# Redistributing TensorE semaphore waits in the fast edge pipeline and dropping its fences

A Trainium2 kernel in raw Bass, reviewed for correctness before it was run.

## The reference

~~~python
import numpy as np
import jax
import jax.numpy as jnp
def _softmax(x, axis=-1):
    return jax.nn.softmax(x, axis=axis)
def _gelu(x):
    return jax.nn.gelu(x, approximate=True)
def _silu(x):
    return jax.nn.silu(x)
def _sigmoid(x):
    return jax.nn.sigmoid(x)
def _layernorm(x, axis=-1, eps=1e-05):
    m = jnp.mean(x, axis=axis, keepdims=True)
    v = jnp.var(x, axis=axis, keepdims=True)
    return (x - m) / jnp.sqrt(v + eps)
def _scatter_add(tgt, idx, src, axis=0):
    return tgt.at[idx].add(src)
def _segment_sum(src, seg, n):
    return jax.ops.segment_sum(src, seg, n)
kernel_name = 'mk_gnn_resnorm_d1_gnn_r32_07449a'
def setup_inputs(seed: int=0):
    np.random.seed(seed)
    _w = jnp.asarray
    def _rec_inputs():
        import jax
        import jax.numpy as jnp
        _gk = jax.random.key(seed)
        x = -0.0003713 + 1 * jax.random.normal(jax.random.fold_in(_gk, 1), (3125, 128), jnp.float32)
        src = jax.random.randint(jax.random.fold_in(_gk, 2), (50000,), 0, 3125, jnp.int32)
        dst = jnp.minimum((3125 * jax.random.uniform(jax.random.fold_in(_gk, 3), (50000,)) ** 2.0).astype(jnp.int32), 99999)
        _o = jnp.argsort(dst, stable=True)
        src = src[_o]
        dst = dst[_o]
        edge_attr_4 = 0.000669165 + 0.999965 * jax.random.normal(jax.random.fold_in(_gk, 11), (50000, 4), jnp.float32)
        return (x, src, dst, edge_attr_4)
    x, src, dst, edge_attr_4 = _rec_inputs()
    def _L0_gnn_setup():
        import jax, jax.numpy as jnp
        import numpy as np
        N_NODES = 3125
        N_EDGES = 18750
        D = 128
        H = 256
        RAW = 4
        STEPS = 4
        EPS = 1e-05
        def _swish(v):
            return v * jax.nn.sigmoid(v)
        def _layernorm(v, g, b):
            m = jnp.mean(v, axis=-1, keepdims=True)
            var = jnp.var(v, axis=-1, keepdims=True)
            return (v - m) * jax.lax.rsqrt(var + EPS) * g + b
        key = jax.random.key(seed)
        ks = jax.random.split(key, 16)
        def w(k, shape, fan_in):
            return jax.random.normal(k, shape, dtype=jnp.float32) / np.sqrt(fan_in)
        x = jax.random.normal(ks[0], (N_NODES, D), dtype=jnp.float32)
        edge_index = jax.random.randint(ks[1], (2, N_EDGES), 0, N_NODES, dtype=jnp.int32)
        edge_attr_raw = jax.random.normal(ks[2], (N_EDGES, RAW), dtype=jnp.float32)
        return {'x': x, 'edge_index': edge_index, 'edge_attr_raw': edge_attr_raw, 'enc_W': w(ks[3], (RAW, D), RAW), 'enc_b': jnp.zeros((D,), jnp.float32), 'eW1': w(ks[4], (3 * D, H), 3 * D), 'eb1': jnp.zeros((H,), jnp.float32), 'eW2': w(ks[5], (H, D), H), 'eb2': jnp.zeros((D,), jnp.float32), 'eg': jnp.ones((D,), jnp.float32), 'ebeta': jnp.zeros((D,), jnp.float32), 'nW1': w(ks[6], (2 * D, H), 2 * D), 'nb1': jnp.zeros((H,), jnp.float32), 'nW2': w(ks[7], (H, D), H), 'nb2': jnp.zeros((D,), jnp.float32), 'ng': jnp.ones((D,), jnp.float32), 'nbeta': jnp.zeros((D,), jnp.float32)}
    _L0_gnn_all = _L0_gnn_setup()
    _L0_gnn_in = {k: v for k, v in _L0_gnn_all.items() if k in ('enc_W', 'enc_b', 'eW1', 'eb1', 'eW2', 'eb2', 'eg', 'ebeta', 'nW1', 'nb1', 'nW2', 'nb2', 'ng', 'nbeta')}
    del _L0_gnn_all
    return {'x': x, 'src': src, 'dst': dst, 'edge_attr_4': edge_attr_4, 'L0_gnn_enc_W': _L0_gnn_in['enc_W'], 'L0_gnn_enc_b': _L0_gnn_in['enc_b'], 'L0_gnn_eW1': _L0_gnn_in['eW1'], 'L0_gnn_eb1': _L0_gnn_in['eb1'], 'L0_gnn_eW2': _L0_gnn_in['eW2'], 'L0_gnn_eb2': _L0_gnn_in['eb2'], 'L0_gnn_eg': _L0_gnn_in['eg'], 'L0_gnn_ebeta': _L0_gnn_in['ebeta'], 'L0_gnn_nW1': _L0_gnn_in['nW1'], 'L0_gnn_nb1': _L0_gnn_in['nb1'], 'L0_gnn_nW2': _L0_gnn_in['nW2'], 'L0_gnn_nb2': _L0_gnn_in['nb2'], 'L0_gnn_ng': _L0_gnn_in['ng'], 'L0_gnn_nbeta': _L0_gnn_in['nbeta']}
def reference(x, src, dst, edge_attr_4, L0_gnn_enc_W, L0_gnn_enc_b, L0_gnn_eW1, L0_gnn_eb1, L0_gnn_eW2, L0_gnn_eb2, L0_gnn_eg, L0_gnn_ebeta, L0_gnn_nW1, L0_gnn_nb1, L0_gnn_nW2, L0_gnn_nb2, L0_gnn_ng, L0_gnn_nbeta):
    import jax
    import jax.numpy as jnp
    def _L0_gnn_ref(x, edge_index, edge_attr_raw, enc_W, enc_b, eW1, eb1, eW2, eb2, eg, ebeta, nW1, nb1, nW2, nb2, ng, nbeta):
        import jax, jax.numpy as jnp
        import numpy as np
        N_NODES = 3125
        N_EDGES = 18750
        D = 128
        H = 256
        RAW = 4
        STEPS = 4
        EPS = 1e-05
        def _swish(v):
            return v * jax.nn.sigmoid(v)
        def _layernorm(v, g, b):
            m = jnp.mean(v, axis=-1, keepdims=True)
            var = jnp.var(v, axis=-1, keepdims=True)
            return (v - m) * jax.lax.rsqrt(var + EPS) * g + b
        src = edge_index[0]
        dst = edge_index[1]
        edge_attr = _swish(edge_attr_raw @ enc_W + enc_b)
        for _ in range(STEPS):
            e_in = jnp.concatenate([edge_attr, x[src], x[dst]], axis=-1)
            e_upd = _layernorm(_swish(e_in @ eW1 + eb1) @ eW2 + eb2, eg, ebeta)
            edge_attr = edge_attr + e_upd
            agg = jax.ops.segment_sum(edge_attr, dst, num_segments=N_NODES)
            n_in = jnp.concatenate([x, agg], axis=-1)
            x = x + _layernorm(_swish(n_in @ nW1 + nb1) @ nW2 + nb2, ng, nbeta)
        return x
    edge_index = jnp.stack([src, dst])
    x = _layernorm(x + _L0_gnn_ref(x, edge_index, edge_attr_4, L0_gnn_enc_W, L0_gnn_enc_b, L0_gnn_eW1, L0_gnn_eb1, L0_gnn_eW2, L0_gnn_eb2, L0_gnn_eg, L0_gnn_ebeta, L0_gnn_nW1, L0_gnn_nb1, L0_gnn_nW2, L0_gnn_nb2, L0_gnn_ng, L0_gnn_nbeta), axis=-1)
    return x
_drawn_inputs = setup_inputs
def setup_inputs(seed=0):
    import zlib
    import numpy as np
    out = dict(_drawn_inputs(seed))
    spreads = {'L0_gnn_enc_b': (0.0, 0.1),
     'L0_gnn_eb1': (0.0, 0.1),
     'L0_gnn_eb2': (0.0, 0.1),
     'L0_gnn_eg': (1.0, 0.2),
     'L0_gnn_ebeta': (0.0, 0.1),
     'L0_gnn_nb1': (0.0, 0.738),
     'L0_gnn_nb2': (0.0, 0.487),
     'L0_gnn_ng': (1.0, 0.2),
     'L0_gnn_nbeta': (0.0, 0.1)}
    factors = {}
    for name, (base, spread) in spreads.items():
        noise = np.random.default_rng([zlib.crc32(name.encode()), seed]).standard_normal(out[name].shape)
        drawn = base * np.exp(spread * noise) if base else spread * noise
        out[name] = jnp.asarray(drawn.astype(out[name].dtype))
    for name, factor in factors.items():
        out[name] = (out[name] * factor).astype(out[name].dtype)
    return out
~~~

## The kernel before

This version passed the check below.

Parts that the change does not touch are left out, as marked.

~~~python
from contextlib import ExitStack
import concourse.bass as bass
from concourse import mybir
F32, F16, F8, I32 = mybir.dt.float32, mybir.dt.float16, mybir.dt.float8e4, mybir.dt.int32
ALU = mybir.AluOpType
ACT = mybir.ActivationFunctionType
AX = mybir.AxisListType
ds = bass.ds
P = 128
N, E = 3125, 50000
D, H, RAW, STEPS, EPS = 128, 256, 4, 4, 1e-5
TPG = 4
GE = TPG * P
G1 = -(-E // GE)
NT = -(-N // P)
NPAD = NT * P
G2 = (E + NT * (GE - 1)) // GE
G2 += G2 % 2
LAST = E - (G1 - 1) * GE
CH = 5
NCH = NT // CH
CW = CH * P
EP, EC = 125, 400
R = 4
R8 = 8
RE = 8
HOLD = 2
R12 = 12
LAG = 4
EARLY = 4
SHIFTS = (16, 24, 32, 40, 48)
HALF_N = P // 2
HALF_E = GE // 2
SORT = 15616
SCRATCH = SORT + GE * 12
ARENA = SCRATCH + 5440
RSQRT_SEED = float(0x5F3759DF)
NEWTON = 3
NEWTON_OPS = 2 + 3 * NEWTON
def build_program(nc, attr_t, x_in, src_in, dst_in, attr_in, enc_W, enc_b, eW1, eb1, eW2, eb2, eg, ebeta,
                  nW1, nb1, nW2, nb2, ng, nbeta, out):
    ctx = ExitStack()
    with ctx:
        def sb(name, shape, dt):
            return ctx.enter_context(nc.sbuf_tensor(name, shape, dt))
        def sem(name):
            return ctx.enter_context(nc.semaphore(name))
        def dram(name, shape, dt):
            return nc.dram_tensor(name, shape, dt, kind="Internal").ap()
# ... lines 50 to 199 left out
        psum = ctx.enter_context(nc.psum_tensor("psum", [P, 8, 512], F32))
# ... lines 201 to 216 left out
        SU = Sems("setup")
        GS = Sems("general")
        Z = Sems("init")
        ES = Sems("edge")
        ND = Sems("node")
# ... lines 222 to 224 left out
        def later(i):
            return not (isinstance(i, int) and i == 0)
        def fence(eng):
            eng.sem_inc(fenced, 1)
        def newton(dve, v, y, tmp, chain, base, a=0, b=NEWTON_OPS):
# ... lines 230 to 290 left out
        NW = 16 * (18 + 2 * TPG)
# ... lines 292 to 544 left out
        class Groups:
            U = R
            def __init__(self, S, lo, hi):
                self.S, self.lo, self.hi = S, lo, hi
            def loop(self, eng, body, back, ahead):
                U = self.U
# ... lines 551 to 566 left out
        class Init:
# ... lines 568 to 570 left out
            def count(self, g):
                return g + 1
            def ring(self, g):
                return 16 * (g // R + 1)
            def sp(self, sp):
                S, here, count, ring = self.S, self.here, self.count, self.ring
                def load(g):
# ... lines 578 to 580 left out
                    if g - R in here:
                        sp.wait_ge(S("oht"), count(g - R))
                        sp.wait_ge(S("atT"), count(g - R))
                    sp.dma_start(at_in[k][:, 0:TPG * RAW].rearrange("p (t w) -> p t w", t=TPG),
                                 attr_p[g * GE:(g + 1) * GE, :].rearrange("(t p) w -> p t w", t=TPG)).then_inc(S(f"at{k}"), 16)
                    sp.dma_start(rel_b[k], rel_rows[g:g + 1, :].rearrange("a e -> (a e)").partition_broadcast(P)).then_inc(S(f"rb{k}"), 16)
                def store_matrices(g):
                    if g not in here:
                        return
                    sp.wait_ge(S("oht"), count(g))
                    sp.wait_ge(S("oh"), count(g))
                    sp.dma_start(matrices[g, :, :], both0[g % R]).then_inc(S(f"oh{g % R}"), 16)
                def store_state(g):
                    if g not in here:
# ... lines 595 to 610 left out
                for j in range(R):
                    g = max(x for x in here if x % R == j)
                    sp.wait_ge(S(f"st{j}"), ring(g))
                    sp.wait_ge(S(f"oh{j}"), ring(g))
                for j in range(2):
                    if self.tiles:
                        sp.wait_ge(S(f"tab{j}"), 16 * len(range(j, NT, 2)))
                sp.wait_ge(S("deg"), self.hi)
            def pe(self, pe):
                S, here, count, ring = self.S, self.here, self.count, self.ring
                def turn(g):
                    if g not in here:
                        return
                    pe.wait_ge(S(f"at{g % R}"), ring(g))
                    if g - 2 in here:
                        pe.wait_ge(S("atlo"), count(g - 2))
# ... lines 627 to 635 left out
                def counts(g):
                    if g not in here:
                        return
                    pe.wait_ge(S("oh"), count(g))
                    if g - 2 in here:
                        pe.wait_ge(S("deg"), count(g - 2))
# ... lines 642 to 671 left out
            def act(self, act):
# ... lines 673 to 689 left out
                def high(g):
# ... lines 691 to 694 left out
                    if g - R in here:
                        act.wait_ge(S(f"st{k}"), ring(g - R))
                    act.copy(st0[k][:, 0, :], e0[k]).then_inc(S("hi"), 1)
                def nodes_turned(t):
# ... lines 699 to 725 left out
            def dve(self, dve):
                S, here, count, ring = self.S, self.here, self.count, self.ring
                def matrices_of(g):
# ... lines 729 to 731 left out
                    if g - R in here:
                        dve.wait_ge(S(f"oh{k}"), ring(g - R))
                        dve.wait_ge(S("degm"), count(g - R))
                    dve.tensor_tensor(oh0[k].rearrange("p (t n) -> p t n", t=TPG),
                                      node_iota[:, :].unsqueeze(1).to_broadcast([P, TPG, P]),
                                      rel_all[:, :, g:g + 1].to_broadcast([P, TPG, P]), ALU.is_equal, saturate=False).then_inc(S("oh"), 1)
                    dve.wait_ge(S(f"rb{k}"), ring(g))
                    dve.tensor_scalar(oht0[k], rel_b[k], part_cmp[:, :], None, ALU.is_equal, saturate=False).then_inc(S("oht"), 1)
                def add_counts(g):
                    if g not in here:
# ... lines 742 to 775 left out
        class Edge(Groups):
            U = R8
# ... lines 778 to 780 left out
            def last_step(self, s):
                return isinstance(s, int) and s == STEPS - 1
            def ring(self, s, i, off, r=R):
                return s * len(range(off % r, self.per_step, r)) + i * (self.U // r) + off // r + 1
            def gathered(self, s, g):
# ... lines 786 to 795 left out
            def sp(self, sp, s):
                S = self.S
                c = lambda g: s * self.per_step + g + 1
                here = range(self.lo, self.hi)
                def load(g):
# ... lines 801 to 807 left out
                    if g - R in here:
                        sp.wait_ge(S("h"), c(g - R))
                    sp.dma_start(oht[k].bitcast(F32), matrices[g, :, GE // 4:GE // 2]).then_inc(S(f"q{k}"), 16)
                    w = sp.value_load(win[0:1, g:g + 1], min_val=0, max_val=N - P)
                    for part in range(2):
                        sp.dma_start(q_win[k][:, part * H:(part + 1) * H],
                                     q_table[ds(w, P), part * H:(part + 1) * H]).then_inc(S(f"q{k}"), 16)
                def load_sum(g):
# ... lines 816 to 818 left out
                    if g - R in here:
                        sp.wait_ge(S("sum"), c(g - R))
                    sp.dma_start(oh[k].bitcast(F32), matrices[g, :, 0:GE // 4]).then_inc(S(f"oh{k}"), 16)
                def store(g):
                    if g not in here or s == STEPS - 1:
# ... lines 824 to 831 left out
                if s < STEPS - 1:
                    for j in range(R):
                        g = max(x for x in here if x % R == j)
                        sp.wait_ge(S(f"out{j}"), 16 * self.ring(s, 0, g))
                sp.wait_ge(S("added"), c(self.hi - 1))
                fence(sp)
            def pool(self, pool, s):
                S = self.S
# ... lines 840 to 850 left out
            def pe_parts(self, pe, s):
                S, U = self.S, self.U
                c = lambda i, off: s * self.per_step + U * i + off + 1
                def turn(i, off):
                    if not self.has(i, off):
                        return
                    k8 = off % R8
                    pe.wait_ge(S(f"st{k8}"), 16 * self.ring(s, i, off, R8))
                    if self.has(i, off - 1):
                        pe.wait_ge(S("eT"), c(i, off - 1))
                    for p in range(2):
                        for t in range(TPG):
# ... lines 863 to 865 left out
                def hidden(i, off):
                    if not self.has(i, off):
                        return
                    k, k2 = off % R, off % 2
                    pe.wait_ge(S(f"q{k}"), 48 * self.ring(s, i, off))
                    if self.has(i, off - 2):
                        pe.wait_ge(S("hl"), c(i, off - 2))
                    fence(pe)
                    for half in range(2):
# ... lines 875 to 884 left out
                    x.then_inc(S("src"), 1)
                    pe.wait_ge(S("eT"), c(i, off))
                    for half in range(2):
                        cols = slice(half * D, (half + 1) * D)
# ... lines 889 to 892 left out
                def output(i, off):
# ... lines 894 to 898 left out
                    pe.matmul(ps_v(k2), ones16[:, :], v_bias[:, :], start=True, stop=False, skip_group_check=True)
                    pe.wait_ge(S("hl"), c(i, off))
                    for t in range(TPG):
                        for half in range(2):
# ... lines 903 to 906 left out
                def node_sums(i, off):
# ... lines 908 to 911 left out
                    if self.has(i, off - 1):
                        pe.wait_ge(S("added"), c(i, off - 1))
                    pe.wait_ge(S(f"oh{k}"), 16 * self.ring(s, i, off))
                    fence(pe)
                    for t in range(TPG):
# ... lines 917 to 933 left out
            def act_parts(self, act, s):
                S, U = self.S, self.U
# ... lines 936 to 959 left out
                def turned(i, off):
# ... lines 961 to 964 left out
                    if self.has(i, off - 2):
                        act.wait_ge(S("h"), c(i, off - 2))
                    act.copy(eT[k2], ps_t[:, :].rearrange("c (k e) -> c k e", k=2)).then_inc(S("eT"), 1)
                def high(i, off):
                    if not self.has(i, off):
# ... lines 970 to 972 left out
                    if self.has(i, off - R):
                        act.wait_ge(S("sum"), c(i, off - R))
                        if not self.last_step(s):
                            act.wait_ge(S(f"out{k}"), 16 * self.ring(s, i, off - R))
                    act.copy(st_out[k][:, 0, :], e_new[k]).then_inc(S("eh"), 1)
                return silu, turned, squares, high
# ... lines 979 to 990 left out
            def dve_slots(self, dve, s):
                S, U = self.S, self.U
                c = lambda i, off: s * self.per_step + U * i + off + 1
                def low(i, off):
# ... lines 995 to 999 left out
                    if self.has(i, off - 2):
                        dve.wait_ge(S("v"), c(i, off - 2))
                    dve.scalar_tensor_tensor(hl[k2], ps_h(k2), 1.0, hh[k2], ALU.mult, ALU.subtract).then_inc(S("hl"), 1)
                def gains(i, off):
                    if not self.has(i, off):
# ... lines 1005 to 1021 left out
                def scale(i, off, t):
# ... lines 1023 to 1025 left out
                    if t == 0:
                        dve.wait_ge(S("newton"), self.newton_base(s, i, off) + NEWTON_OPS)
                        dve.wait_ge(S("gu"), c(i, off))
                        dve.wait_ge(S(f"st{k8}"), 16 * self.ring(s, i, off, R8))
                        if self.has(i, off - R):
                            dve.wait_ge(S("el"), c(i, off - R))
# ... lines 1032 to 1051 left out
                def add_window(i, off, w):
                    if not self.has(i, off):
                        return
                    if self.has(i, off - 1):
                        dve.wait_ge(S("added"), c(i, off - 1))
                    dve.wait_ge(S("sum"), c(i, off))
                    dve.tensor_tensor(agg[:, ds(w, P)], agg[:, ds(w, P)], ps_a[:, 0:P], ALU.add).then_inc(S("added"), 1)
                def slot(i, j):
                    w = window(i, j - LAG - 3)
                    low(i, j)
                    if j % 2:
# ... lines 1063 to 1073 left out
                        gains(i, j - 1)
                    else:
                        root(i, j - 4, 9, 10)
                        add_window(i, j - LAG - 3, w)
# ... lines 1078 to 1085 left out
                slot = self.dve_slots(dve, s)
                def body(i):
                    for j in range(self.U):
                        slot(i, j)
                self.loop(dve, body, back=LAG + 3, ahead=0)
        class Fast:
            def __init__(self, S):
                self.S = S
            def ring(self, n, r=R):
                return n // r + 1
            def gathered(self, n):
                return self.S(f"rows{n % R}"), 16 * TPG * self.ring(n)
            def newton_base(self, n):
                return n // 2 * NEWTON_OPS
            def loaded(self, n):
                return self.S(f"st{n % RE}"), 16 * (self.ring(n, RE) - self.before(n % RE, RE))
            def before(self, k, r):
                return len(range(k, G1, r))
            def input_loads(self, sp):
                def load(n):
                    k = n % R
                    if n >= R:
                        sp.wait_ge(Z("oht"), n - R + 1)
                        sp.wait_ge(Z("encm"), n - R + 1)
                    count = min(GE, E - n * GE)
                    sp.dma_start(at5[k][0:RAW, 0:count], attr_t[:, n * GE:n * GE + count]).then_inc(Z(f"at{k}"), 16)
                    sp.dma_start(rel_w[k], rel_rows[n:n + 1, :].rearrange("a e -> (a e)").partition_broadcast(P)).then_inc(Z(f"rb{k}"), 16)
                return load
            def begin_sp(self, sp):
                load = self.input_loads(sp)
                sp.wait_ge(Z("one"), R)
                for n in range(R):
                    load(n)
                for t in range(NT):
                    sp.wait_ge(Z("tab_lo"), t + 1)
                    sp.dma_start(node_tables[:, t * P:(t + 1) * P, :].rearrange("k n e -> n k e"),
                                 pq[t % R].rearrange("p k s e -> p k (s e)")).then_inc(Z(f"tab{t % R}"), 16)
                for k in range(R):
                    sp.wait_ge(Z(f"tab{k}"), 16 * len(range(k, NT, R)))
            def encoded(self, n):
                return ps_v(n % 2) if n >= 2 else psum[:, 7, :]
            def encodes(self, pe):
                def encode(n):
                    if n >= G1:
                        return
                    pe.wait_ge(Z(f"at{n % R}"), 16 * self.ring(n))
                    if n == 1:
                        pe.wait_ge(Z("enc"), n)
                    if n >= 4:
                        pe.wait_ge(self.S("gu"), n - 3)
                    pe.matmul(self.encoded(n), enc5[:, :], at5[n % R][0:RAW + 1, :],
                              start=True, stop=True, skip_group_check=True).then_inc(Z("encm"), 1)
                return encode
            def begin_pe(self, pe):
                quads = -(-NT // TPG)
                def turn(q):
                    if q >= quads:
                        return
                    if q >= 3:
                        pe.wait_ge(Z("tab_xT"), q - 2)
                    for t in range(q * TPG, min((q + 1) * TPG, NT)):
                        x = pe.transpose(psum[:, 4 + q % 3, (t % TPG) * P:(t % TPG + 1) * P], x_all[:, t, :], ident32[:, :])
                    x.then_inc(Z("tab_turn"), 1)
                def project(t):
                    pe.wait_ge(Z("tab_xT"), t // TPG + 1)
                    if t >= R:
                        pe.wait_ge(Z("tab_lo"), t - R + 1)
                    pe.matmul(psum[:, t % R, :], xT_all[:, t * P:(t + 1) * P], w_pq[:, :, :].rearrange("p k h -> p (k h)"),
                              start=True, stop=False, skip_group_check=True)
                    pe.matmul(psum[:, t % R, 0:H], ones16[:, :], p_bias[:, :], start=False, stop=True,
                              skip_group_check=True).then_inc(Z("tab_pq"), 1)
                encode = self.encodes(pe)
                turn(0)
                turn(1)
                for t in range(NT):
                    project(t)
                    if t % TPG == 0:
                        turn(t // TPG + 2)
                    if t in (2, 8):
                        encode((2, 8).index(t))
            def encode_acts(self, act):
                def silu(n):
                    if n >= G1:
                        return
                    act.wait_ge(Z("encm"), n + 1)
                    if n >= 2:
                        act.wait_ge(Z("lo"), n - 1)
                    act.activation(e0f[n % 2], self.encoded(n), ACT.Silu).then_inc(Z("enc"), 1)
                def high(n):
                    if n >= G1:
                        return
# ... lines 1177 to 1202 left out
            def first_matrices(self, dve):
                def matrices_of(n):
# ... lines 1205 to 1207 left out
                    if n >= R12:
                        dve.wait_ge(self.S("sum"), n - R12 + 1)
                        dve.wait_ge(self.S(f"oh{k}"), 16 * self.ring(n - R12))
                    dve.wait_ge(Z(f"rb{k}"), 16 * self.ring(n))
                    dve.tensor_scalar(oht[n % R12], rel_w[k], part_cmp[:, :], None, ALU.is_equal, saturate=False).then_inc(Z("oht"), 1)
                    dve.tensor_tensor(oh[n % R12].rearrange("p (t n) -> p t n", t=TPG),
                                      node_iota[:, :].unsqueeze(1).to_broadcast([P, TPG, P]),
                                      rel_all[:, :, n:n + 1].to_broadcast([P, TPG, P]), ALU.is_equal, saturate=False).then_inc(Z("oh"), 1)
                def low(n):
                    if n >= G1:
# ... lines 1218 to 1233 left out
            def sp(self, sp, s, node):
                S = self.S
                load_inputs = self.input_loads(sp)
                def store_matrices(n):
                    sp.wait_ge(Z("oh"), n + 1)
                    sp.dma_start(matrices[n, :, :], both[n % R12]).then_inc(S(f"oh{n % R}"), 16)
                def load_state(n):
                    sp.wait_ge(S("turned") if n - RE < G1 else S("new"), n - RE + 1)
                    sp.wait_ge(S(f"out{(n - G1) % R}"), 16 * self.ring(n - G1))
                    sp.dma_start(st_in[n % RE].rearrange("p k e -> p (k e)"), state[n % G1, :, :]).then_inc(S(f"st{n % RE}"), 16)
                def load_matrices(n):
                    sp.wait_ge(S("h"), n - R + 1)
                    sp.wait_ge(S("sum"), n - R12 + 1)
                    sp.dma_start(both[n % R12], matrices[n % G1, :, :]).then_inc(S(f"oh{n % R}"), 16)
                def load_rows(n):
                    k = n % R
                    if s == 0 and n >= R:
                        sp.wait_ge(S("h"), n - R + 1)
                    for h in range(2):
# ... lines 1253 to 1259 left out
                for n in range(first, first + G1 + LAG + 6):
                    if first + 3 <= n < first + G1:
                        if s:
                            load_state(n)
                            load_matrices(n)
                        elif n + 1 < G1:
                            load_inputs(n + 1)
                    if s == 0 and 3 <= n < G1 + 3:
                        store_matrices(n - 3)
                    if first <= n - LAG - 6 < first + G1 and s < STEPS - 1:
                        store(n - LAG - 6)
                    if n < first + G1:
                        load_rows(n)
                if s == 0:
                    for k in range(R):
                        sp.wait_ge(S(f"oh{k}"), 16 * self.before(k, R))
                if s < STEPS - 1:
                    for n in range(first + G1, first + G1 + 3):
                        load_state(n)
                        load_matrices(n)
                node(sp, s)
            def pool(self, pool, s):
                S = self.S
                if s:
                    for t in range(CH):
                        pool.wait_ge(ND(f"tab{t}"), 16 * NCH * s)
                else:
                    for k in range(R):
                        pool.wait_ge(Z(f"tab{k}"), 16 * len(range(k, NT, R)))
                for n in range(s * G1, (s + 1) * G1):
                    if n >= R:
                        pool.wait_ge(S("src"), n - R + 1)
                    for t in range(TPG):
                        if t == HOLD and n > R:
                            pool.wait_ge(S("v"), n - R)
                        pool.indirect_dma_start(
                            out=rows[n % R][:, t, :], out_offset=None, in_=p_table,
                            in_offset=bass.IndirectOffsetOnAxis(ap=idx_all[:, n % G1, t:t + 1], axis=0),
                        ).then_inc(S(f"rows{n % R}"), 16)
            def pe(self, pe, s, node):
                S = self.S
                first, last = s * G1, (s + 1) * G1 - 1
                def hidden(n):
                    k, k2 = n % R, n % 2
                    both_hot = oht[n % R12]
                    if s:
                        pe.wait_ge(S(f"oh{k}"), 16 * self.ring(n))
                    else:
                        pe.wait_ge(Z("oht"), n + 1)
                    pe.wait_ge(S(f"q{k}"), 32 * self.ring(n))
                    if n >= 2:
                        pe.wait_ge(S("hl"), n - 1)
                    fence(pe)
                    for half in range(2):
                        for h in range(2):
                            pe.matmul(ps_h(k2)[:, half, h * HALF_E:(h + 1) * HALF_E],
                                      q_win[k][:, h * H + half * D:h * H + half * D + D],
                                      both_hot[:, h * HALF_E:(h + 1) * HALF_E],
                                      start=h == 0, stop=False, skip_group_check=True)
                    pe.wait_ge(*self.gathered(n))
                    for t in range(TPG):
                        for half in range(2):
                            for p in range(2):
                                x = pe.matmul(ps_h(k2)[:, half, t * P:(t + 1) * P],
                                              rows[k][:, t, p * H + half * D:p * H + half * D + D], ident16[:, :],
                                              start=False, stop=False, skip_group_check=True)
                    x.then_inc(S("src"), 1)
                    if s:
                        pe.wait_ge(S("eT"), n - G1 + 1)
                    else:
                        pe.wait_ge(Z("lo"), n + 1)
                    old = eT[k2] if s else turned_in[n % RE]
                    for half in range(2):
                        cols = slice(half * D, (half + 1) * D)
                        for w, p in ((w1_hi, 0), (w1_hi, 1), (w1_lo, 0)):
                            x = pe.matmul(ps_h(k2)[:, half, :], w[:, cols], old[:, p, :],
                                          start=False, stop=w is w1_lo, skip_group_check=True)
                    x.then_inc(S("h"), 1)
                def turn(n):
                    if not first <= n <= last or s == 0:
                        return
                    pe.wait_ge(*self.loaded(n))
                    if n > G1:
                        pe.wait_ge(S("eT"), n - G1)
                    for p in range(2):
                        for t in range(TPG):
                            m = p * TPG + t
                            x = pe.transpose(ps_t[:, m * P:(m + 1) * P], st_in[n % RE][:, p, t * P:(t + 1) * P], ident16[:, :])
                    x.then_inc(S("transposed"), 1)
                def output(n):
                    k2 = n % 2
                    if s == 0 and n >= 2:
                        pe.wait_ge(S("seed"), n - 1)
                    else:
                        if n >= 2:
                            pe.wait_ge(S("gu"), n - 1)
                        if s == 0:
                            pe.wait_ge(Z("enc"), n + 3)
                        pe.matmul(ps_v(k2), ones16[:, :], v_bias[:, :], start=True, stop=False, skip_group_check=True)
                    pe.wait_ge(S("hl"), n + 1)
                    for t in range(TPG):
                        for half in range(2):
                            for h, w in ((hh, w2_hi), (hh, w2_lo), (hl, w2_hi)):
                                x = pe.matmul(ps_v(k2)[:, t * P:(t + 1) * P], h[k2][:, half, t * P:(t + 1) * P], w[:, half, :],
                                              start=False, stop=half == 1 and h is hl, skip_group_check=True)
                    x.then_inc(S("v"), 1)
                def turn_back(n):
                    if n < first or s:
                        return
                    if n:
                        pe.wait_ge(S("new"), n)
                    for t in range(TPG):
                        for p in range(2):
                            x = pe.matmul(ps_e[:, t * P:(t + 1) * P], turned_in[n % RE][:, p, t * P:(t + 1) * P], ident16[:, :],
                                          start=t == 0 and p == 0, stop=p == 1, skip_group_check=True)
                    x.then_inc(S("turned"), 1)
                def node_sums(n):
                    if n < first:
                        return
                    pe.wait_ge(S("el"), n + 1)
                    if n:
                        pe.wait_ge(S("added"), n)
                    if s == 0:
                        pe.wait_ge(Z("oh"), n + 1)
                    fence(pe)
                    for t in range(TPG if s == 0 else 0):
                        pe.matmul(ps_a[:, P:2 * P], ones16[:, :], oh[n % R12][:, t * P:(t + 1) * P],
                                  start=t == 0, stop=t == TPG - 1, skip_group_check=True)
                    for t in range(TPG):
                        for p in range(2):
                            x = pe.matmul(ps_a[:, 0:P], st_out[n % R][:, p, t * P:(t + 1) * P], oh[n % R12][:, t * P:(t + 1) * P],
                                          start=t == 0 and p == 0, stop=t == TPG - 1 and p == 1, skip_group_check=True)
                    x.then_inc(S("sum"), 1)
                chunk_hidden, node_output, node_tables_of = node.pe_parts(pe, s)
                def node_hidden(c):
                    if s == 0:
                        pe.wait_ge(SU("seeded"), c + 1)
                    chunk_hidden(c)
                encode = self.encodes(pe) if s == 0 else nothing
                if s:
                    pe.wait_ge(ND("plo"), NT * s)
                else:
                    pe.wait_ge(Z("tab_lo"), NT)
                turn(first)
                for n in range(first, last + 1):
                    hidden(n)
                    turn(n + 1)
                    if n > first:
                        output(n - 1)
                    turn_back(n - LAG)
                    node_sums(n - LAG - 3)
                    encode(n + 2)
                output(last)
                turn_back(last - 3)
                node_sums(last - 6)
                node_hidden(0)
                turn_back(last - 2)
                node_sums(last - 5)
                node_hidden(1)
                turn_back(last - 1)
                node_sums(last - 4)
                pe.wait_ge(S("gu"), last + 1)
                node_output(0, nothing)
                turn_back(last)
                node_sums(last - 3)
                node_hidden(2)
                node_sums(last - 2)
                node_output(1, nothing)
                node_sums(last - 1)
                node_hidden(3)
                node_sums(last)
                node_output(2, nothing)
                pe.wait_ge(S("added"), last + 1)
                node_tables_of(0)
                node_output(3, nothing)
# ... lines 1435 to 1440 left out
            def act(self, act, s, node):
                S = self.S
                first, last = s * G1, (s + 1) * G1 - 1
                def silu(n):
# ... lines 1445 to 1449 left out
                    act.activation(ps_h(k2), ps_h(k2), ACT.Silu).then_inc(S("h32"), 1)
                def seed(n):
                    if s or n < 2:
                        return
                    act.wait_ge(S("gu"), n - 1)
                    act.wait_ge(Z("enc"), min(n + 3, G1))
                    act.copy(ps_v(n % 2).rearrange("p (t f) -> p t f", t=TPG),
                             v_row[:, :].unsqueeze(1).to_broadcast([P, TPG, D])).then_inc(S("seed"), 1)
                def squares(n):
                    k2, pair = n % 2, n // 2 % 2
                    act.wait_ge(S("v"), n + 1)
                    if n >= 2:
                        act.wait_ge(S("sq"), n - 1)
                    if n % 2 == 0 and n >= 4:
                        act.wait_ge(S("newton"), self.newton_base(n - 4) + NEWTON_OPS)
                    for t in range(TPG):
# ... lines 1466 to 1469 left out
                def high(n):
# ... lines 1471 to 1474 left out
                    if n >= R:
                        act.wait_ge(S("sum"), n - R + 1)
                        if n - R < (STEPS - 1) * G1:
                            act.wait_ge(S(f"out{k}"), 16 * self.ring(n - R))
                    act.copy(st_out[k][:, 0, :], e_new[k]).then_inc(S("eh"), 1)
                node_hidden, node_output, node_tables_of, normalise = node.act_parts(act, s)
                def turned(n):
                    if not first <= n <= last or s == 0:
                        return
                    act.wait_ge(S("transposed"), n - G1 + 1)
                    if n - 2 >= G1:
                        act.wait_ge(S("h"), n - 1)
                    act.copy(eT[n % 2], ps_t[:, :].rearrange("c (k e) -> c k e", k=2)).then_inc(S("eT"), 1)
                encode_silu, encode_high = self.encode_acts(act) if s == 0 else (nothing, nothing)
                turned(first)
# ... lines 1490 to 1522 left out
            def dve(self, dve, s, node):
                S = self.S
# ... lines 1525 to 1527 left out
                def low(n):
# ... lines 1529 to 1533 left out
                    if n >= 2:
                        dve.wait_ge(S("v"), n - 1)
                    dve.scalar_tensor_tensor(hl[k2], ps_h(k2), 1.0, hh[k2], ALU.mult, ALU.subtract).then_inc(S("hl"), 1)
                def gains(n):
                    if not here(n):
# ... lines 1539 to 1591 left out
                def add_window(n, w):
                    if not here(n):
                        return
                    if n:
                        dve.wait_ge(S("added"), n)
                    dve.wait_ge(S("sum"), n + 1)
                    if s == 0:
                        dve.tensor_tensor(agg_deg[:, :, ds(w, P)], agg_deg[:, :, ds(w, P)],
                                          ps_a[:, 0:2 * P].rearrange("p (k f) -> p k f", k=2), ALU.add).then_inc(S("added"), 1)
                    else:
                        dve.tensor_tensor(agg[:, ds(w, P)], agg[:, ds(w, P)], ps_a[:, 0:P], ALU.add).then_inc(S("added"), 1)
                def seed_chunk(c):
                    if s:
                        return
                    dve.wait_ge(S("added"), last + 1 if c == NCH - 1 else last - LAG - 3)
                    cols = slice(c * CW, (c + 1) * CW)
                    dve.scalar_tensor_tensor(agg[:, cols], degree[:, cols], beta_sum[:, :], agg[:, cols],
# ... lines 1609 to 1673 left out
        HALF = CW // 2
        QUARTERS = [(half, m) for half in range(2) for m in range(2)]
# ... lines 1676 to 1681 left out
        class Node:
# ... lines 1683 to 1698 left out
            def sp(self, sp, s):
                S = self.S
# ... lines 1701 to 1722 left out
            def pe_parts(self, pe, s):
                S = self.S
# ... lines 1725 to 1735 left out
                def output(c, after):
# ... lines 1737 to 1741 left out
                    for t in range(CH):
                        pe.wait_ge(S("act1"), 4 * a + (2 if t < 2 else 4))
                        pe.matmul(ps_u(t), ones16[:, :], u_bias[:, :], start=True, stop=False, skip_group_check=True)
                        for k in range(2):
# ... lines 1746 to 1775 left out
            def act_parts(self, act, s):
                S = self.S
# ... lines 1778 to 1824 left out
            def dve_parts(self, dve, s):
                S = self.S
# ... lines 1827 to 1895 left out
        def general_or_not(eng, then, otherwise=lambda: None):
            with eng.If(eng.value_load(flag[0:1, 0:1], min_val=0, max_val=1) > 0):
                then()
            with eng.Else():
                eng.nop()
                otherwise()
        def step_bias(dve, s, seed=True, seeds=1):
            k = SU("bias")
            dve.tensor_tensor(beta_sum[:, :], beta_sum[:, :], beta_col[:, :], ALU.add).then_inc(k, 1)
# ... lines 1905 to 1991 left out
_INS = ['x', 'src', 'dst', 'edge_attr_4', 'L0_gnn_enc_W', 'L0_gnn_enc_b', 'L0_gnn_eW1', 'L0_gnn_eb1',
        'L0_gnn_eW2', 'L0_gnn_eb2', 'L0_gnn_eg', 'L0_gnn_ebeta', 'L0_gnn_nW1', 'L0_gnn_nb1', 'L0_gnn_nW2',
        'L0_gnn_nb2', 'L0_gnn_ng', 'L0_gnn_nbeta']
def kernel(**inputs):
# ... lines 1996 to 2001 left out
    for name in _INS:
        a = _np.ascontiguousarray(inputs[name])
        arrays[f"in_{name}"] = a
        args.append(nc.dram_tensor(f"in_{name}", a.shape, _mybir.dt.from_np(a.dtype), kind="ExternalInput").ap())
    args.append(nc.dram_tensor("out_0", (N, D), _mybir.dt.float32, kind="ExternalOutput").ap())
    attr_t = _np.ascontiguousarray(_np.asarray(inputs["edge_attr_4"]).T)
    arrays["in_edge_attr_t"] = attr_t
    args.insert(0, nc.dram_tensor("in_edge_attr_t", attr_t.shape, _mybir.dt.from_np(attr_t.dtype), kind="ExternalInput").ap())
# ... lines 2010 to 2013 left out
~~~

## The change

The change removes TensorE waits that an earlier wait in the same instruction stream already implies. The remaining waits move to points in the middle of matmul bursts, where they should already be satisfied. With few waits left in a row ahead of `hidden` and `node_sums`, the two `fence(pe)` instructions there are dropped as well. The aim is a denser TensorE stream with the same ordering.

~~~diff
--- before.py
+++ after.py
@@ -1127,9 +1127,10 @@
             def encodes(self, pe):
                 def encode(n):
                     if n >= G1:
                         return
-                    pe.wait_ge(Z(f"at{n % R}"), 16 * self.ring(n))
+                    if n < LAG + 2:
+                        pe.wait_ge(Z(f"at{n % R}"), 16 * self.ring(n))
                     if n == 1:
                         pe.wait_ge(Z("enc"), n)
                     if n >= 4:
                         pe.wait_ge(self.S("gu"), n - 3)
@@ -1301,16 +1302,11 @@
                 first, last = s * G1, (s + 1) * G1 - 1
                 def hidden(n):
                     k, k2 = n % R, n % 2
                     both_hot = oht[n % R12]
-                    if s:
-                        pe.wait_ge(S(f"oh{k}"), 16 * self.ring(n))
-                    else:
+                    if s == 0 and n < 2:
                         pe.wait_ge(Z("oht"), n + 1)
                     pe.wait_ge(S(f"q{k}"), 32 * self.ring(n))
-                    if n >= 2:
-                        pe.wait_ge(S("hl"), n - 1)
-                    fence(pe)
                     for half in range(2):
                         for h in range(2):
                             pe.matmul(ps_h(k2)[:, half, h * HALF_E:(h + 1) * HALF_E],
                                       q_win[k][:, h * H + half * D:h * H + half * D + D],
@@ -1330,35 +1326,41 @@
                         pe.wait_ge(Z("lo"), n + 1)
                     old = eT[k2] if s else turned_in[n % RE]
                     for half in range(2):
                         cols = slice(half * D, (half + 1) * D)
+                        if half and s == 0 and n >= 3:
+                            pe.wait_ge(S("seed"), n - 2)
                         for w, p in ((w1_hi, 0), (w1_hi, 1), (w1_lo, 0)):
                             x = pe.matmul(ps_h(k2)[:, half, :], w[:, cols], old[:, p, :],
                                           start=False, stop=w is w1_lo, skip_group_check=True)
                     x.then_inc(S("h"), 1)
                 def turn(n):
                     if not first <= n <= last or s == 0:
                         return
                     pe.wait_ge(*self.loaded(n))
-                    if n > G1:
-                        pe.wait_ge(S("eT"), n - G1)
                     for p in range(2):
+                        if p:
+                            pe.wait_ge(S(f"oh{n % R}"), 16 * self.ring(n))
                         for t in range(TPG):
                             m = p * TPG + t
                             x = pe.transpose(ps_t[:, m * P:(m + 1) * P], st_in[n % RE][:, p, t * P:(t + 1) * P], ident16[:, :])
                     x.then_inc(S("transposed"), 1)
                 def output(n):
                     k2 = n % 2
-                    if s == 0 and n >= 2:
+                    if s == 0 and n == last:
                         pe.wait_ge(S("seed"), n - 1)
-                    else:
+                    if s or n < 2:
                         if n >= 2:
                             pe.wait_ge(S("gu"), n - 1)
                         if s == 0:
                             pe.wait_ge(Z("enc"), n + 3)
                         pe.matmul(ps_v(k2), ones16[:, :], v_bias[:, :], start=True, stop=False, skip_group_check=True)
                     pe.wait_ge(S("hl"), n + 1)
                     for t in range(TPG):
+                        if t == 1 and s == 0 and n + 2 <= last:
+                            pe.wait_ge(Z("oht"), n + 3)
+                        if t == TPG - 1 and n - 6 > first:
+                            pe.wait_ge(S("added"), n - 6)
                         for half in range(2):
                             for h, w in ((hh, w2_hi), (hh, w2_lo), (hl, w2_hi)):
                                 x = pe.matmul(ps_v(k2)[:, t * P:(t + 1) * P], h[k2][:, half, t * P:(t + 1) * P], w[:, half, :],
                                               start=False, stop=half == 1 and h is hl, skip_group_check=True)
@@ -1368,21 +1370,20 @@
                         return
                     if n:
                         pe.wait_ge(S("new"), n)
                     for t in range(TPG):
+                        if t == 2 and n + LAG + 2 < G1:
+                            pe.wait_ge(Z(f"at{(n + LAG + 2) % R}"), 16 * self.ring(n + LAG + 2))
                         for p in range(2):
                             x = pe.matmul(ps_e[:, t * P:(t + 1) * P], turned_in[n % RE][:, p, t * P:(t + 1) * P], ident16[:, :],
                                           start=t == 0 and p == 0, stop=p == 1, skip_group_check=True)
                     x.then_inc(S("turned"), 1)
                 def node_sums(n):
                     if n < first:
                         return
                     pe.wait_ge(S("el"), n + 1)
-                    if n:
+                    if n == first and n or n + 6 > last:
                         pe.wait_ge(S("added"), n)
-                    if s == 0:
-                        pe.wait_ge(Z("oh"), n + 1)
-                    fence(pe)
                     for t in range(TPG if s == 0 else 0):
                         pe.matmul(ps_a[:, P:2 * P], ones16[:, :], oh[n % R12][:, t * P:(t + 1) * P],
                                   start=t == 0, stop=t == TPG - 1, skip_group_check=True)
                     for t in range(TPG):
~~~

## The check

The check is the build for the chip, then a run in the instruction-level simulator with its race detector on. The run must end, and the outputs must be finite and agree with the reference within bounds. The ways it can end:

A. it passes
B. a data race: two accesses to the same memory (SBUF, PSUM or DRAM) that nothing orders, a PSUM bank conflict among them
C. a semaphore race: a wait that different increments can meet, or an increment or clear that is not ordered with a wait and can change what the wait sees
D. deadlock or hang: instructions wait on each other for ever, whether the build finds the cycle, the simulator stops, or the run times out
E. NaN or inf turns up in an output or on the way
F. wrong values: finite, but they differ from the reference by more than the check allows
G. a read of memory that was never written or still holds another tile's data, or an access out of bounds
H. the build refuses the kernel: no space, an operand or instruction that the hardware rules do not allow, or a check of the builder such as low-precision accumulation
I. the chip stops the program with an error

## The review, before the run

Constants: G1 = 98, LAG = 4, and `last` = 97 in step 0. TensorE trip n runs `hidden(n)`, `turn(n+1)`, `output(n-1)`, `turn_back(n-4)`, `node_sums(n-7)`, `encode(n+2)`. Each removed wait needs an earlier TensorE wait that already implies it.

**Removed waits and their cover**
- `ps_h` reuse: `hidden(n)` needed `hl` ≥ n-1. `output(n-2)` in trip n-1 waits `hl` ≥ n-1, and `output(last)` carries this across steps. Safe.
- `ps_t` reuse: `turn(n)` needed `eT` ≥ n-G1. `hidden(n-1)` waits exactly that just before, and the previous step's last `hidden` covers `turn(first)`. Safe.
- Matrices, s > 0: `oh{k}` ≥ 16*ring(n) now sits in `turn(n)`, which always precedes `hidden(n)`. `load_matrices(n)` needs `h` ≥ n-3 and `sum` ≥ n-11, both from earlier trips. The next load on that semaphore waits for `hidden(n)`.
- Matrices, s = 0: trips 0 and 1 wait explicitly. For n ≥ 2, `output(n-2)` waits `oht` ≥ n+1 in trip n-1. `output(95)` waits 98, which covers `hidden(97)`.
- `Z("oh")` in `node_sums`: VectorE writes `oht(n)` then `oh(n)`, so a later `oht` covers all but `oh(97)`. That one precedes `el(97)`, evidently also VectorE's, in the same stream. `store_matrices` already relied on VectorE order, waiting only for `oh` before copying both halves.
- `ps_a` reuse: `node_sums(j)` needs `added` ≥ j. For first < j ≤ last-6, `output(j+6)` waits it before that call. j = last-6 follows `output(last)`. j ≥ last-5 and a nonzero `first` wait explicitly. No gap.
- `ps_v` seed: `hidden(n)`, n ≥ 3, waits `seed` ≥ n-2, which is what `output(n-1)` used to need. `output(last)` keeps its own wait.
- Attributes: `encode(0..5)` wait directly. For n ≥ 6, `turn_back(n-6)` waits `at` for n in the same trip before `encode(n)`. The guard `n + LAG + 2 < G1` matches.

**Moves that could deadlock**
- `at` in `turn_back(m)`: load m+6 needs `encm` ≥ m+3 (trip m) and `oht` ≥ m+3 (already waited). Earlier SP work needs `h` ≥ m+1. No cycle.
- `added` ≥ m-6 in `output(m)`: `node_sums(m-7)` ran in trip m. If Fast follows Edge's visible slot, `add_window(m-7)` belongs to slot m, before anything there needs `v(m)`.
- `oht` ≥ n+3 in `output(n)`: `matrices_of(n+2)` must precede any VectorE work waiting for `v(n)`, notably `gains(n)`. The old kernel only proves it precedes `low(n+2)`. Its input ring is released by encode and matrices n-2, which fits matrices built two slots ahead.
- `seed(n-1)` inside `hidden(n)`: this deserves the least trust. If ScalarE issued `silu(n)` before `seed(n-1)`, `silu` would wait for `h(n)` and TensorE for the seed, forever. The ScalarE loop is not shown. The seed needs `encode(n+1)` from TensorE trip n-1 and `gains(n-3)`, so it can run before `silu(n)`. The opposite order would have stalled the old pipeline after every `hidden`, which makes it unlikely.

**Fences and other checks**
- `fence` only increments `fenced`. At most three waits now stand in a row (`tab_lo`, `oht`, `q`). The old `turn(first)` already had three with no fence (`plo`, `loaded`, `eT`).
- The Trainium skill's PSUM page says colliding accesses to one bank raise an error, so bank reuse matters. Each reuse of `ps_h`, `ps_t`, `ps_v` and `ps_a` above stays ordered.
- Operands, start flags, shapes and arithmetic are unchanged. In step 0 the bias matmul still runs only for n < 2.
- Semaphore increments are unchanged apart from `fenced`, on which no visible line waits.

Chances: A 69%, B 9%, C 3%, D 15%, E 1%, F 1%, G 1%, H 1%, I 0%.

Forecast: A

## The result

The version passed the check. It also gave the right result on a Trainium2 chip.

## An earlier try

An earlier version of this change failed with a data race:

~~~text
PsumBankConflict: PSUM bank conflict (core 0): PE WRITE(psum) and the earlier Activation WRITE(psum) both use PSUM bank 5, partitions 0-31, and nothing orders them: the earlier instruction is Activation instruction #1002 and engine PE is only synchronized with Activation instructions through #996. Two engines may not access one 2048-byte PSUM bank within the same 32-partition quadrant at the same time, reads included and whether or not their bytes overlap (here partitions 0-127 on Activation and 0-127 on PE): the bank is one single-ported RAM per partition and the hardware does not arbitrate. On trn2 the NEFF runs to completion and NRT reports TRAINIUM_NC_ERROR_TYPE_PSUM_COLLISION (NRT_EXEC_COMPLETED_WITH_ERR, code 1004), a colliding read can return corrupted data and a colliding Activation or DVE write is mostly dropped; measured for every pairing of a PE write, an Activation read or write and a DVE read or write in one block, clean across quadrants and across banks. Order the two with a semaphore wait, or put them on different banks. (neuron-cc's scheduler fences such pairs, in a pass concourse does not run; Tile serializes the accesses to each PSUM bank.)
[cut]
~~~

From that version to this one:

~~~diff
--- before.py
+++ after.py
@@ -1340,18 +1340,20 @@
                     for p in range(2):
                         if p:
                             pe.wait_ge(S(f"oh{n % R}"), 16 * self.ring(n))
                         for t in range(TPG):
                             m = p * TPG + t
                             x = pe.transpose(ps_t[:, m * P:(m + 1) * P], st_in[n % RE][:, p, t * P:(t + 1) * P], ident16[:, :])
                     x.then_inc(S("transposed"), 1)
                 def output(n):
                     k2 = n % 2
+                    if s == 0 and n == last:
+                        pe.wait_ge(S("seed"), n - 1)
                     if s or n < 2:
                         if n >= 2:
                             pe.wait_ge(S("gu"), n - 1)
                         if s == 0:
                             pe.wait_ge(Z("enc"), n + 3)
                         pe.matmul(ps_v(k2), ones16[:, :], v_bias[:, :], start=True, stop=False, skip_group_check=True)
                     pe.wait_ge(S("hl"), n + 1)
                     for t in range(TPG):
                         if t == 1 and s == 0 and n + 2 <= last:
~~~

## Which parts matter

Each of these was run through the same check:

- the change without its part at lines 1131 to 1131 (from `pe.wait_ge(Z(f"at{n % R}"), 16 * self.ring(n))`) of the kernel before: passed the check
- the change without its part at lines 1305 to 1312 (from `if s:`) of the kernel before: passed the check
- the change without its part at lines 1334 to 1345 (from `for w, p in ((w1_hi, 0), (w1_hi, 1), (w1_lo, 0)):`) of the kernel before: failed with a data race ("PsumBankConflict: PSUM bank conflict (core 0): PE WRITE(psum) and the earlier Activation READ(psum) both use PSUM bank 4, partitions 0-31, and nothing orders them: the earlier instruction is Activation instruction #56 and engine PE is only synchronized with Activation instructions through #51. Two engines may not access one 2048-byte PSUM bank within the same 32-partition quadrant at the same time, reads included and whether or not their bytes overlap (here partitions 0-127 on Activation and 0-127 on PE): the bank is one single-ported RAM per partition a")

## Why

**Output accumulator, step 0.** This is the place the runs decide. TensorE accumulates into `ps_v(k2)` after ScalarE has written the bias there with `act.copy(ps_v(n % 2)...)`, which raises `seed`. Earlier, ScalarE also reads the same banks through `act.activation(e0f[n % 2], self.encoded(n), ACT.Silu)`, because `encoded(n)` is `ps_v(n % 2)` for n >= 2.

`seed` starts at n = 2, so `output(m)` needs `seed` >= m-1. Trip n runs `hidden(n)` and then `output(n-1)`, so the wait `seed` >= n-2 inside `hidden(n)` is exactly the need of `output(n-1)`. It covers `output(2)` to `output(96)`. No `hidden(98)` exists in step 0, so `output(97)` needs its own wait, `if s == 0 and n == last`, for 96.

The earlier try differs from this version only by that last wait. `hidden(97)` then ordered TensorE only up to `seed` 95. The tool named a TensorE write against an earlier Activation write in bank 5. This fits `seed(97)` and `output(97)` in `ps_v(1)`; the bank number of `ps_v(1)` is inferred, since its definition is left out.

Leaving out the part at lines 1334 to 1345 removes the wait in `hidden`. The tool then reported a TensorE write against an Activation read in bank 4, at Activation instruction #56. The likely pair is `output(2)` and the Silu read of `encoded(4)` in `ps_v(0)`. `seed(2)` waits for `enc` >= 5, so one wait on `seed` normally covers that read as well. Leaving it out also restored the `eT` wait and removed the `oh` wait in `turn`. Both act only for s > 0, so they do not explain a step-0 conflict.

**No cycle at that wait.** In TensorE order, `output(n-3)` and `encode(n+1)` come before `hidden(n)`. `seed(n-1)` needs `gu` >= n-2 and `enc` up to n+2, which rest on those. ScalarE must issue `seed(n-1)` before `silu(n)`. Its loop is left out, and the passing run shows no hang.

**Node sums bank.** `node_sums(j)` needs `added` >= j. `output(j+6)` waits for it earlier in the same trip for first < j < last-6, and `output(last)` does so for j = last-6. `n == first and n or n + 6 > last` waits explicitly for the rest. Testing `n + 5 > last` would leave `node_sums(last-5)` without a printed TensorE wait for the `added` value it needs before it writes `ps_a` (not run).

**Hidden bank and one-hot matrices.** `output(n-2)` waits for `hl` >= n-1 before `hidden(n)`. In step 0 it also waits for `oht` >= n+1; trips 0 and 1 wait directly. In later steps `turn(n)` waits for `oh` before `hidden(n)`. Restoring the old waits and the fence in `hidden` (lines 1305 to 1312) also passed.

**Attributes.** `encode(0)` to `encode(5)` wait directly. For n >= 6, `turn_back(n-6)` waits for `at` of n in the same trip. Restoring the wait in `encode` unconditionally also passed.

**Not settled.** The moved `oht`, `added` and `at` waits were not taken out one by one, and the removed `oh` wait in `node_sums` and its dropped fence were not put back (not run). What the fences were for is not visible in the printed code.

## On a chip

This version gave the right result on a Trainium2 chip, which settles the inputs tried but not every timing. The Trainium skill's PSUM page says that a colliding read near the edge of the overlap can return wrong data without an error, so the ordering rests on the waits in the code and on the race detector more than on one clean run. Beyond that one right result without them, nothing shown says whether the dropped fences matter on the chip.

## The review in hindsight

The forecast was right. The step that decided it is: "`hidden(n)`, n ≥ 3, waits `seed` ≥ n-2, which is what `output(n-1)` used to need. `output(last)` keeps its own wait." The earlier try failed for lack of exactly that last wait, and the leave-out run failed, as far as its message shows, for lack of the first.

The review chose the right place to trust least but looked there mainly for a deadlock (D 15% against B 9%). Both shown failures near it were PSUM bank conflicts. It did not spell out what else the wait orders, though moving the same value to an earlier point kept all of it. `seed(n)` waits for `enc`, so the wait also orders TensorE behind the Silu reads up to `encoded(n + 2)`, which uses the bank that `seed(n)` writes, as the printed lines of `seed` and `encoded` show.

## What to carry to other kernels

When a wait moves from one stage into another stage of a software pipeline, find the last trip in which the new host stage runs and check whether the stage it covers runs once more in the epilogue. Here that one extra trip needed its own wait, and without it the detector reported a PSUM bank conflict. Before deleting or moving a wait, list everything it orders through the producer's own waits, since one wait can cover an earlier read of the same bank as well as the write it names.
